# A change to a kernel

A Trainium2 kernel in raw Bass. Each change is traced through the code before it is run; then its result is given, and at the end why.

## The inputs

From the reference program:

~~~python
kernel_name = 'mk_adaln_attn_ffn_d1_seqx_r8_e2ea29'
~~~

The reference program's inputs, by name, type and shape:

~~~text
x: float32 [8, 128, 128]
fside_BxSxS_0: float32 [8, 128, 128]
itok_B_18_1004: int32 [8]
condB_tauraws: float32 [8]
cond_256: float32 [8, 32]
condB_bn2: float32 [8]
cond_1024: float32 [8, 128]
L0_cond_Wq: float32 [128, 128]
L0_cond_bq: float32 [128]
L0_cond_Wk: float32 [128, 128]
L0_cond_bk: float32 [128]
L0_cond_Wv: float32 [128, 128]
L0_cond_bv: float32 [128]
L0_cond_Wo: float32 [128, 128]
L0_cond_bo: float32 [128]
L0_cond_b_prev: float32 [1, 1, 128]
L0_cond_b_self: float32 [1, 1, 128]
L0_attn_wq: float32 [128, 128]
L0_attn_wkv: float32 [256, 128]
L0_attn_wo: float32 [128, 128]
L0_attn_gamma: float32 [128]
L0_attn_beta: float32 [128]
L0_cond2_tau_ctx: float32 []
L0_cond2_Wg: float32 [128, 256]
L0_cond2_bg: float32 [128]
L0_cond2_Wn1: float32 [32, 128]
L0_cond2_bn1: float32 [32]
L0_cond2_Wsoma: float32 [128, 128]
L0_cond2_bsoma: float32 [128]
L0_cond2_Wtemp: float32 [128, 128]
L0_cond2_btemp: float32 [128]
L0_cond2_Wout: float32 [128, 128]
L0_cond2_gamma: float32 [128]
L0_cond2_beta: float32 [128]
L0_ffn_W1: float32 [8, 128, 512]
L0_ffn_b1: float32 [8, 512]
L0_ffn_W2: float32 [8, 512, 128]
L0_ffn_b2: float32 [8, 128]
L0_ffn_Wr: float32 [128, 8]
L0_ffn_br: float32 [8]
~~~

## The kernel

This version passes the check below. Parts that the changes do not touch are left out, as marked.

~~~python
from contextlib import ExitStack
import concourse.bass as bass
from concourse import mybir
ALU = mybir.AluOpType
ACT = mybir.ActivationFunctionType
AX = mybir.AxisListType
F32 = mybir.dt.float32
BF16 = mybir.dt.bfloat16
I32 = mybir.dt.int32
U32 = mybir.dt.uint32
def fused_layer(nc, A, out):
    NB, T, D = A["x"].shape
    H = 16
    DH = D // H
    G = H // 4
    HALF = NB // 2
    HT = HALF * T
    NT = NB * T
    WINDOW = 16
    NE, _, FF = A["L0_ffn_W1"].shape
    FC = FF // 128
    ND = A["cond_1024"].shape[0]
    NH1 = A["cond_256"].shape[1]
    TILES = NT // 128 + NE - 1
    SCALE = float(DH) ** -0.5
    MASKED = -1.0e30
# ... lines 27 to 30 left out
    KROWS = 96
    R0 = KROWS - NPROD
    RMASK = R0 - 1
    ctx = ExitStack()
    with ctx:
        sb = lambda name, shape, dt=F32: ctx.enter_context(nc.sbuf_tensor("t_" + name, shape, dt))
        sem = lambda name: ctx.enter_context(nc.semaphore(name))
# ... lines 38 to 44 stand in the diff
        pos_row = sb("pos_row", [1, NB, T])
        len_i = sb("len_i", [1, NB], I32)
# ... lines 47 to 55 left out
        ROW = 2 * D + 2
        GATE, TOKEN = 2 * D, 2 * D + 1
        rows = sb("rows", [128, NB, ROW])
        z, x1 = rows[:, :, 0:D], rows[:, :, D:2 * D]
        s2_tok = rows[:].rearrange("p b c -> p (b c)")[:, 0:NB * D].rearrange("p (b c) -> p b c", b=NB)
# ... lines 61 to 65 left out
        Qs_all = sb("Qs", [128, 2, H, HT], BF16)
        Ks_all = sb("Ks", [128, 2, H, HT], BF16)
        Qs, Ks = Qs_all[0:KROWS], Ks_all[0:KROWS]
# ... lines 69 to 73 left out
        s_self = sb("s_self", [128, NB, H])
        mx = sb("mx", [128, NB, H])
# ... lines 76 to 82 stand in the diff
        wv = sb("wv", [128, 2, D])
        attn = sb("attn", [128, 2, D])
# ... lines 85 to 99 left out
        wn2_raw = sb("wn2_raw", [ND, NH1])
        wC = sb("wC", [128, 6, D])
        wn1T = sb("wn1T", [128, NH1])
        wn2T = sb("wn2T", [NH1, ND])
        bg_bc = sb("bg_bc", [128, D])
        bn2_bc = sb("bn2_bc", [128, ND])
        blend = sb("blend", [128, ND, D])
        bl_small = sb("bl_small", [128, D])
        tau = sb("tau", [128, ND + 1])
        tau2 = sb("tau2", [128, ND + 1])
        diff = sb("diff", [128, 128])
        ema = sb("ema", [128, ND + 1, 128])
# ... lines 112 to 114 left out
        ctxT = s2T
        mod = sb("mod", [128, NB, ND])
# ... lines 117 to 124 stand in the diff
        cand = sb("cand", [128, NB, NE])
        emin = sb("emin", [128, NB])
        onehotb = sb("onehotb", [128, 2 * NB, NE], BF16)
        gexp = sb("gexp", [128, NB, NE])
# ... lines 129 to 131 left out
        cmp = sb("cmp", [128, NE, NB])
        tiles_e = sb("tiles_e", [128, NE])
        tri8 = sb("tri8", [128, NE, NE])
        incl = sb("incl", [128, NE])
        excl = sb("excl", [128, NE])
        slotf = sb("slotf", [128, NB])
        slot = sb("slot", [128, NB], U32)
        tile_no = sb("tile_no", [1, TILES])
        tmap_c = sb("tmap_c", [1, TILES, NE])
        tmap_f = sb("tmap_f", [1, TILES])
        tmap = sb("tmap", [1, TILES], I32)
        zsT = sb("zsT", [128, 2, 128])
        empty_row = sb("empty_row", [128, ROW])
        flat = lambda buf, pattern: buf[:].rearrange(pattern)
        q_room = flat(Qs_all, "p a h t -> p (a h t)").bitcast(F32)
        k_room = flat(Ks_all, "p a h t -> p (a h t)").bitcast(F32)
        v_room = flat(v_pad, "p b h e -> p (b h e)")
        t_room = flat(tokA, "p b a c -> p (b a c)")
        cut3 = lambda room, at, n, m: room[:, at:at + n * m].rearrange("p (n m) -> p n m", n=n)
        Gb = q_room[:, 0:2 * ND * D].rearrange("p (k d c) -> p k d c", k=2, d=ND)
        at = 2 * ND * D
        gateT, h1T, zT = (q_room[:, at + i * NT:at + (i + 1) * NT] for i in range(3))
# ... lines 154 to 174 stand in the diff
        LAG_PVTR, LAG_OUT = 8, 11
# ... lines 176 to 182 stand in the diff
        order = [("trS2_0", 6), ("trX_0", 7), ("bcols", 0), ("bbc", 1), ("qT_0", 2), ("kT_0", 3), ("trS2_1", 4),
                 ("trX_1", 5), ("qT_1", 0), ("kT_1", 1)]
        order += [(f"tok_{b}", 6 + b % 2) for b in range(HALF)] + [("vp_0", 2)]
        alternating = [f"tok_{b}" for b in range(HALF, NB)] + ["vp_1"]
        for t in range(TURNS):
            if t % G == 2:
                alternating += {1: ["wB"], 2: ["wO"], 3: ["wC1"], 4: ["wC2"]}.get(t // G, [])
            alternating += [f"{name}_{half}" for half in handoff(t, QK) for name in ("bq", "bk")]
            alternating += [f"bv_{half}" for half in handoff(t, VW)]
            for lag, name in ((LAG_PVTR, "pvtr"), (LAG_OUT, "attnT")):
                u = t - lag
                if 0 <= u < UNITS and u % G == G - 1:
                    alternating += [f"{name}_{u // G}"]
            alternating += [f"y0T_{half}" for half in handoff(t, Y0)]
            u = t - WINDOW_AT - LAG_WOUT
# ... lines 198 to 205 left out
        for name, bank in order:
# ... lines 207 to 211 left out
        def job_wait_free(eng, name):
            bank, n = job[name]
            if n:
                eng.wait_ge(misc_read[bank], n)
        def job_full(ins, name):
            ins.then_inc(misc_full[job[name][0]], 1)
        def job_wait_full(eng, name):
            eng.wait_ge(misc_full[job[name][0]], job[name][1] + 1)
        def job_read(ins, name):
            ins.then_inc(misc_read[job[name][0]], 1)
# ... lines 222 to 234 left out
        s2_full, s2_read = sem("s2_full"), sem("s2_read")
        pv_full, pv_read = sem("pv_full"), sem("pv_read")
        pv_done = sem("pv_done")
# ... lines 238 to 242 left out
        dve_step = sem("dve_step")
# ... lines 244 to 247 left out
        rest_ready = sem("rest_ready")
        mid_ready = sem("mid_ready")
# ... lines 250 to 256 stand in the diff
        x1_ready, xb_ready = sem("x1_ready"), sem("xb_ready")
        band_ready = sem("band_ready")
# ... lines 259 to 266 left out
        lgm_sub, gexp_ready, onehot_ready, slot_ready, tmap_ready = sem("lgm_sub"), sem("gexp_ready"), sem("onehot_ready"), sem("slot_ready"), sem("tmap_ready")
        b_split, b_out = sem("b_split"), sem("b_out")
        z_zeroed, z_out = sem("z_zeroed"), sem("z_out")
        zs_in = [sem(f"zs_in{i}") for i in range(3)]
# ... lines 271 to 277 stand in the diff
        half_of = lambda b: b // HALF
        bc_mid = lambda ap, n: ap.unsqueeze(1).broadcast_to([ap.shape[0], n, ap.shape[1]])
# ... lines 280 to 282 left out
        def _(sp):
            col = lambda a: a.rearrange("(p o) -> p o", o=1)
            sp.dma_start(s2_tok[:], A["fside_BxSxS_0"].rearrange("b s c -> s b c")).then_inc(ld_s2, 16)
            sp.dma_start(x_tok[:], A["x"].rearrange("b s c -> s b c")).then_inc(ld_x, 16)
            for i, n in enumerate(("q", "k")):
                sp.dma_start(wqkv[:, i, :], A[f"L0_cond_W{n}"]).then_inc(ld_wa, 16)
                sp.dma_start(bqkv_bc[:, i, :], A[f"L0_cond_b{n}"].partition_broadcast(128)).then_inc(ld_wa, 16)
            sp.dma_start(cols[:, BPREV:BPREV + 1], A["L0_cond_b_prev"].rearrange("a b c -> c (a b)")).then_inc(ld_cols, 16)
            sp.dma_start(cols[:, BSELF:BSELF + 1], A["L0_cond_b_self"].rearrange("a b c -> c (a b)")).then_inc(ld_cols, 16)
            sp.dma_start(len_i[:], A["itok_B_18_1004"].rearrange("(o b) -> o b", o=1)).then_inc(ld_len, 16)
            sp.dma_start(wqkv[:, 2, :], A["L0_cond_Wv"]).then_inc(ld_wv, 16)
            sp.dma_start(bqkv_bc[:, 2, :], A["L0_cond_bv"].partition_broadcast(128)).then_inc(ld_wv, 16)
            sp.dma_start(wo[:], A["L0_cond_Wo"]).then_inc(ld_wb, 16)
            sp.dma_start(w_raw[:, 0, :], A["L0_attn_wq"]).then_inc(ld_wb, 16)
            sp.dma_start(w_raw[:, 1:3, :], A["L0_attn_wkv"].rearrange("(a p) c -> p a c", a=2)).then_inc(ld_wb, 16)
            sp.dma_start(wo_raw[:], A["L0_attn_wo"]).then_inc(ld_wb, 16)
            sp.dma_start(bo_bc[:], A["L0_cond_bo"].partition_broadcast(128)).then_inc(ld_wb, 16)
            sp.dma_start(cols[:, BO:BO + 1], col(A["L0_cond_bo"])).then_inc(ld_wb, 16)
            sp.dma_start(tau[:, 0:1], A["L0_cond2_tau_ctx"].partition_broadcast(128)).then_inc(ld_tau, 16)
            sp.dma_start(tau[:, 1:], A["condB_tauraws"].partition_broadcast(128)).then_inc(ld_tau, 16)
            sp.dma_start(blend[:], A["cond_1024"].partition_broadcast(128)).then_inc(ld_blend, 16)
            def constant_rows(half):
                row = mask_row[:, half * HALF:half * HALF + HALF, :].rearrange("o b t -> o (b t)")
                sp.dma_start(Ks[RMASK:R0, half], bc_mid(row, H)).then_inc(rows_in[half], 16)
                sp.dma_start(Qs[RMASK:R0, half], bc_mid(ones_row[:, 0:HT], H)).then_inc(rows_in[half], 16)
            def stack_up(att, half):
                n = 2 * att + half
                for part in range(3):
                    for which, stack in enumerate((Qs, Ks)):
# ... lines 312 to 321 left out
            stack_up(0, 0)
            sp.wait_ge(stack_zero, 4)
# ... lines 324 to 331 stand in the diff
            for i, n in enumerate(("Wsoma", "Wtemp", "Wout")):
# ... lines 333 to 338 stand in the diff
            sp.dma_start(cols[:, BSOMA:BSOMA + 1], col(A["L0_cond2_bsoma"])).then_inc(ld_c, 16)
            sp.dma_start(cols[:, BTEMP:BTEMP + 1], col(A["L0_cond2_btemp"])).then_inc(ld_c, 16)
            sp.dma_start(cols[0:NH1, BN1:BN1 + 1], col(A["L0_cond2_bn1"])).then_inc(ld_c, 16)
            sp.dma_start(wr[:], A["L0_ffn_Wr"]).then_inc(ld_c, 16)
            sp.wait_ge(tile_zero, 1)
            sp.dma_start(z_dram.rearrange("(i p) c -> p i c", p=128), bc_mid(empty_row[:], TILES)).then_inc(z_zeroed, 16)
            sp.wait_ge(b_split, 3)
            sp.dma_start(b_dram.rearrange("q e f -> e q f"), b_parts[:]).then_inc(b_out, 16)
            for half in range(2):
                sp.wait_ge(s2_full, G * HALF * (half + 1))
                sp.dma_start(Qs[RMASK:R0, half], bc_mid(ones_row[:, HT:2 * HT], H)).then_inc(stack_in[half], 16)
# ... lines 350 to 352 left out
            sp.dma_start(b_rows[0:3], b_dram).then_inc(ld_brow, 16)
            sp.wait_ge(sb_full, G * NB)
# ... lines 355 to 364 stand in the diff
            steps = [0]
            def link(ins):
                steps[0] += 1
                ins.then_inc(pool_step, 1)
                pool.wait_ge(pool_step, steps[0])
            link(pool.memset(ident[:], 1.0))
            zero_rows = lambda stack, half: pool.memset(stack[0:64, half].bitcast(F32), 0.0).then_inc(stack_zero, 1)
            pool.affine_select(ident[:], ident[:], pattern=[[1, 128]], compare_op=ALU.is_equal, fill=0.0,
                               base=0, channel_multiplier=-1).then_inc(consts_ready, 1)
            link(pool.memset(ones_row[:, HT:2 * HT], 0.0))
            pool.memset(ones_row[:, 0:HT], 1.0).then_inc(row_ready, 1)
            pool.iota(pos_row[:], pattern=[[0, NB], [1, T]], base=0, channel_multiplier=0,
                      allow_small_or_imprecise_dtypes=True).then_inc(pool_pos, 1)
            pool.wait_ge(consts_ready, 1)
            pool.tensor_copy(identb[:], ident[:]).then_inc(consts_ready, 1)
            zero_rows(Qs, 0)
            zero_rows(Ks, 0)
            def zero_values(half):
                bs = slice(half * HALF, half * HALF + HALF)
# ... lines 384 to 386 left out
            zero_rows(Qs, 1)
            zero_rows(Ks, 1)
            zero_values(1)
            link(pool.iota(diff[:], pattern=[[1, 128]], base=0, channel_multiplier=-1,
# ... lines 391 to 393 left out
            pool.iota(empty_row[:, TOKEN:TOKEN + 1].bitcast(I32), pattern=[[0, 1]], base=NT, channel_multiplier=1)\
                .then_inc(tile_zero, 1)
# ... lines 396 to 406 stand in the diff
            link(pool.tensor_tensor(bl_small[:], blend[:, 0, :], blend[:, 1, :], ALU.add))
            for d in range(2, ND - 1):
                link(pool.tensor_tensor(bl_small[:], bl_small[:], blend[:, d, :], ALU.add))
# ... lines 410 to 416 stand in the diff
            pool.tensor_copy(b_parts[:, 1, :], b_rest[:]).then_inc(b_split, 1)
            pool.wait_ge(b_split, 2)
            pool.tensor_tensor(b_parts[:, 2, :], b_rest[:], b_parts[:, 1, :], ALU.subtract).then_inc(b_split, 1)
            pool.wait_ge(ema_exp, 1)
            pool.affine_select(ema[:], ema[:], pattern=[[0, ND + 1], [1, 128]], compare_op=ALU.is_ge,
                               fill=0.0, base=0, channel_multiplier=-1).then_inc(ema_ready, 1)
            pool.wait_ge(ld_g1, 32)
            job_wait_full(pool, "trX_1")
            pool.tensor_tensor(xb[:], x_tok[:], bc_mid(beta1[:], NB), ALU.add).then_inc(xb_ready, 1)
            link(pool.memset(onehotb[:, 0:NB], 0.0))
            link(pool.memset(onesb[:], 1.0))
            link(pool.affine_select(trib[:], onesb[:], pattern=[[1, 128]], compare_op=ALU.is_gt, fill=0.0,
                                    base=0, channel_multiplier=-1))
            link(pool.iota(em8[:], pattern=[[1, NE]], base=-NE, channel_multiplier=0,
# ... lines 431 to 436 left out
            pool.affine_select(tri8[:], tri8[:], pattern=[[1, NE], [-1, NE]], compare_op=ALU.is_gt, fill=0.0,
                               base=0, channel_multiplier=0).then_inc(rank_consts, 1)
# ... lines 439 to 444 left out
            pool.memset(b_rows[:], 0.0).then_inc(brow_zero, 1)
# ... lines 446 to 451 left out
            for b in range(NB):
# ... lines 453 to 457 left out
                ds = slice(ND - PD, ND)
# ... lines 459 to 468 left out
            for b in range(NB):
                pool.indirect_dma_start(out=z_dram, out_offset=bass.IndirectOffsetOnAxis(slot[:, b:b + 1], 0),
                                        in_=rows[:, b, :], in_offset=None).then_inc(z_out, 16)
# ... lines 472 to 477 left out
            pool.wait_ge(y_out, 16 * TILES)
        @block.tensor
        def _(pe):
# ... lines 481 to 497 left out
            def project_qk(half):
                cs = slice(half * HT, half * HT + HT)
# ... lines 500 to 511 left out
            def stacked(stack, b, h):
                return stack[:, half_of(b), h, (b % HALF) * T:(b % HALF + 1) * T]
# ... lines 514 to 528 left out
            def scores(b, g):
# ... lines 530 to 535 left out
                if u >= 2:
                    pe.wait_ge(s2_read, u - 1)
                for j in range(4):
                    h = 4 * g + j
                    o = S2B[u % 2][:, j * T:(j + 1) * T]
                    pe.matmul(o, stacked(Ks, b, h), stacked(Qs, b, h), start=True, stop=False)
                    m = pe.matmul(o, negm[:, b, h:h + 1].broadcast_to([128, 128]), identb[:], start=False, stop=True)
                m.then_inc(s2_full, 1)
            def values(b, g):
                u = b * G + g
                pe.wait_ge(s2_read, u + 1)
                if g == 0:
                    job_wait_read(pe, f"vp_{half_of(b)}")
                    if b >= 2:
# ... lines 550 to 556 stand in the diff
            def project_window_y(half):
                job_wait_read(pe, f"attnT_{half * HALF + HALF - 1}")
# ... lines 559 to 566 left out
            def weight_job(i):
# ... lines 568 to 570 left out
                if i == 2:
# ... lines 572 to 585 stand in the diff
            pe.wait_ge(ld_wa, 16 * 4)
            pe.wait_ge(ld_cols, 16 * 2)
            job_wait_free(pe, "bcols")
            for i, added in enumerate((BSELF, BPREV)):
                o = bank_of("bcols")[:, i:i + 1]
                pe.matmul(o, w_dh[:, i, :], cols[:, added:added + 1], start=True, stop=False)
                m = pe.matmul(o, b_dh[:, i, :], ident[0:1, 0:1], start=False, stop=True)
            job_full(m, "bcols")
# ... lines 594 to 601 left out
            def window_scores(b, g):
                u = b * G + g
# ... lines 604 to 610 stand in the diff
                    pe.wait_ge(sb_read, u - 3)
# ... lines 612 to 629 stand in the diff
                if b == 0:
# ... lines 631 to 634 left out
                pe.matmul(o, attnT[:, b * T:(b + 1) * T], wo[:], start=True, stop=False)
                for g in range(G):
                    m = pe.matmul(o, pv_sb[:, b % 2, g * T:(g + 1) * T], woT[:, g, :], start=False, stop=(g == G - 1))
                job_full(m, name)
            for t in range(TURNS):
                if t < UNITS:
# ... lines 641 to 687 left out
            def ema_front(half):
# ... lines 689 to 694 left out
                if half == 0:
                    job_wait_read(pe, "wC1")
                    job_wait_read(pe, "wC2")
# ... lines 698 to 706 left out
            def traces(b):
                pe.wait_ge(Gd_ready, b + 1)
                pe.wait_ge(Gp_ready, b + 1)
                if b == 0:
                    pe.wait_ge(sb_read, UNITS)
# ... lines 712 to 731 left out
            for half in range(2):
# ... lines 733 to 737 left out
                by_batch(f"lg_{half}", half, [tok(zT)], [wr[:]], NE)
# ... lines 739 to 741 left out
            bank = bank_of("rank")
            oh = onehotb[:].rearrange("p b e -> p (b e)")
            W = NB * NE
            pe.matmul(bank[:, 0:W], trib[:], oh[:, W:2 * W], start=True, stop=False)
            for k in range(1, NB):
                pe.matmul(bank[:, 0:W], onesb[:], oh[:, W - k * NE:2 * W - k * NE], start=False, stop=(k == NB - 1))
            for b in range(NB):
                m = pe.matmul(bank[:, W:W + NE], onesb[:], oh[:, W + b * NE:W + (b + 1) * NE], start=(b == 0),
# ... lines 750 to 798 stand in the diff
                job_wait_full(act, name)
# ... lines 800 to 803 left out
                bank = bank_of(name)
                add = {} if bias is None else {"bias": bias}
                act.activation(parts[:, n % 2, which, 0, :], bank[:, 0:HT], ACT.Identity, **add).then_inc(high_ready, 1)
                job_read(act.activation(qf[:, which, :], bank[:, 0:HT], ACT.Identity, **add), name)
            def split_middle(which, n):
                act.wait_ge(rest_ready, 2 * n + which + 1)
                act.copy(parts[:, n % 2, which, 1, :], rest[:, which, :]).then_inc(mid_ready, 1)
            job_wait_read(act, "bcols")
            for half in range(2):
                split_high(f"qT_{half}", 0, half, ecols[:, 0:1])
                split_high(f"kT_{half}", 1, half, ecols[:, 1:2])
                split_middle(0, half)
# ... lines 816 to 824 stand in the diff
                if half == 0:
                    act.wait_ge(ld_wb, 16 * 6)
                job_read(act.activation(y0T[:, half * HT:half * HT + HT], bank_of(name)[:, :], ACT.Identity,
                                        bias=cols[:, BO:BO + 1]), name)
# ... lines 829 to 831 left out
            def split_window_middle(half):
                split_middle(0, 2 + half)
# ... lines 834 to 841 stand in the diff
                    job_wait_full(act, f"y_{b-2}")
                else:
                    job_wait_full(act, f"pvtr_{NB-2+b}")
                act.copy(pv_sb[:, b % 2, :], PVB[b % 2][:, :]).then_inc(pv_read, 1)
            act.wait_ge(tau_abs, 1)
            act.activation(tau2[:], tau2[:], ACT.Exp, scale=-1.0).then_inc(tau_exp, 1)
            act.wait_ge(tau_exp, 1)
            act.activation(tau2[:], tau2[:], ACT.Ln, bias=1.0).then_inc(tau_exp, 1)
            for t in range(TURNS):
                if t >= G and t % G == 0 and t <= UNITS:
                    b = t // G - 1
                    act.wait_ge(sshift_ready, b + 1)
                    act.activation(w_self[:, b, :], sshift[:, b, :], ACT.Exp, scale=SCALE).then_inc(wself_ready, 1)
                u = t - LAG_SCORES
                if 0 <= u < UNITS:
                    weights_of(u)
                u = t - LAG_VALUES - 1
                if 0 <= u < UNITS and u % G == G - 1:
                    b = u // G
                    act.wait_ge(pv_done, G * (b + 1))
                    if b >= 2:
                        job_wait_full(act, f"pvtr_{b-2}")
                    act.copy(pv_sb[:, b % 2, :], PVB[b % 2][:, :]).then_inc(pv_read, 1)
# ... lines 865 to 872 left out
                if t == 2 * G:
                    act.wait_ge(blend_sub, 1)
                    act.activation(blend[:], blend[:], ACT.Exp).then_inc(blend_exp, 1)
# ... lines 876 to 896 left out
            def front(half):
# ... lines 898 to 903 left out
                job_read(act.activation(cut(h1T, half), bank_of(name)[0:NH1, :], ACT.Gelu,
                                        bias=cols[0:NH1, BN1:BN1 + 1]), name)
                name = f"soma_{half}"
                job_wait_full(act, name)
                job_read(act.activation(cut(somaT, half), bank_of(name)[:, :], ACT.Gelu,
                                        bias=cols[:, BSOMA:BSOMA + 1]), name)
                bs = slice(half * HALF, half * HALF + HALF)
                job_wait_read(act, f"gate_{half}")
                act.activation(wgate[:, bs, :], wgate[:, bs, :], ACT.Sigmoid).then_inc(gate_sig, 1)
                job_wait_read(act, f"mod_{half}")
                act.activation(mod[:, bs, :], mod[:, bs, :], ACT.Sigmoid).then_inc(mod_sig, 1)
            def back(half):
                act.wait_ge(G_used, HALF * (half + 1))
                act.copy(cut(tempT, half), ps[half][:, :]).then_inc(ema_read, 1)
                name = f"tg_{half}"
                job_wait_full(act, name)
                job_read(act.activation(cut(gateT, half), bank_of(name)[:, :], ACT.Sigmoid,
                                        bias=cols[:, BTEMP:BTEMP + 1]), name)
# ... lines 922 to 927 left out
            for half in range(2):
# ... lines 929 to 946 stand in the diff
            def link(ins, s=dve_step):
                counts[id(s)] = counts.get(id(s), 0) + 1
                ins.then_inc(s, 1)
                dve.wait_ge(s, counts[id(s)])
            def link_job(ins, name):
                job_read(ins, name)
                job_wait_read(dve, name)
            def evac_transposes(name, dst):
                job_wait_full(dve, name)
                job_read(dve.tensor_copy(dst, bank_of(name)[:, 0:HT]), name)
# ... lines 957 to 1050 left out
            def weight_copies(i):
# ... lines 1052 to 1056 left out
                if i == 1:
                    job_wait_full(dve, "wB")
                    bank = bank_of("wB")
                    hd, dh = "p (h d) -> p h d", "p (d h) -> p h d"
                    kv = bank[:, 128:384].rearrange("p (h e) -> p h e", e=2 * DH)
                    dve.tensor_copy(wB[:, 0, :].rearrange(dh, d=DH), bank[:, 0:128].rearrange(hd, d=DH))
                    dve.tensor_copy(wB[:, 1, :].rearrange(dh, d=DH), kv[:, :, 0:DH])
                    link_job(dve.tensor_copy(wB[:, 2, :].rearrange(hd, d=DH), kv[:, :, DH:]), "wB")
                if i == 2:
                    job_wait_full(dve, "wO")
                    link_job(dve.tensor_copy(woT[:].rearrange("p g c -> p (g c)"), bank_of("wO")[:, :]), "wO")
                if i == 3:
                    job_wait_full(dve, "wC1")
                    link_job(dve.tensor_copy(wC[:, 0:4, :].rearrange("p g c -> p (g c)"), bank_of("wC1")[:, :]), "wC1")
                if i == 4:
                    dve.wait_ge(blend_sum, 1)
                    dve.reciprocal(bl_small[:], bl_small[:]).then_inc(blend_inv, 1)
                    job_wait_full(dve, "wC2")
# ... lines 1075 to 1081 stand in the diff
                dve.wait_ge(pv_done, G * HALF * (half + 1))
                for i in range(HALF):
                    m = dve.tensor_copy(v_pad[:, half * HALF + i, :, 0:DH],
                                        bank_of(name)[:, i * D:(i + 1) * D].rearrange("p (h d) -> p h d", d=DH))
                job_read(m, name)
# ... lines 1087 to 1090 left out
            def norm_half(n, buf, half, gamma, into, addend, done):
                bs = slice(half * HALF, half * HALF + HALF)
                dve.wait_ge(rstd_ready, n + 1)
                for b in range(half * HALF, half * HALF + HALF):
                    m = dve.tensor_scalar(buf[:, b, :], buf[:, b, :], mv[:, b, 0:1], rstd[:, b:b + 1],
                                          ALU.subtract, ALU.mult)
                link(m)
                link(dve.tensor_tensor(buf[:, bs, :], buf[:, bs, :], bc_mid(gamma[:], HALF), ALU.mult))
                link(dve.tensor_tensor(into[:, bs, :], buf[:, bs, :], addend, ALU.add), done)
            def residual(b):
# ... lines 1101 to 1105 left out
                link_job(dve.tensor_tensor(x1[:, b, :], bank_of(name)[:, 0:D], bo_bc[:], ALU.add), name)
                statistics(x1[:, b, :], b, b)
# ... lines 1108 to 1114 stand in the diff
                        shift(t // G)
                if t in (2, 3, 4, 5):
# ... lines 1117 to 1147 left out
            def gated_inputs(half):
                bs = slice(half * HALF, half * HALF + HALF)
                dve.wait_ge(gate_sig, half + 1)
                dve.tensor_tensor(wgate[:, bs, :], wgate[:, bs, :], x1[:, bs, :], ALU.mult).then_inc(gated_ready, 1)
# ... lines 1152 to 1164 left out
            def gated_soma(half):
                cs = slice(half * HT, half * HT + HT)
                job_wait_read(dve, f"tg_{half}")
                job_wait_read(dve, f"soma_{half}")
                dve.tensor_tensor(gateT[:, cs], gateT[:, cs], somaT[:, cs], ALU.mult).then_inc(sg_ready, 1)
# ... lines 1170 to 1199 left out
            dve.tensor_tensor(gexp[:], lg[:], bc_last(lgm[:], NE), ALU.subtract).then_inc(lgm_sub, 1)
# ... lines 1201 to 1204 left out
            dve.tensor_tensor(onehot, cand[:], bc_last(emin[:], NE), ALU.is_equal).then_inc(onehot_ready, 1)
            dve.wait_ge(gexp_ready, 1)
            link(dve.tensor_reduce(gsum[:], gexp[:], AX.X, ALU.add))
            dve.reciprocal(rows[:, :, GATE], gsum[:]).then_inc(gate_ready, 1)
            job_wait_full(dve, "rank")
            bank = bank_of("rank")
            W = NB * NE
            link(dve.tensor_tensor(cmp[:], bc_last(bank[:, W:W + NE], NB), bc_mid(k128[:], NE), ALU.is_gt))
            link(dve.tensor_reduce(tiles_e[:], cmp[:], AX.X, ALU.add))
            link(dve.tensor_tensor(cmp[:], tri8[:], bc_mid(tiles_e[:], NE), ALU.mult))
            link(dve.tensor_reduce(excl[:], cmp[:], AX.X, ALU.add))
            link_job(dve.scalar_tensor_tensor(cand[:], bc_mid(excl[:], NB), 128.0,
                                              bank[:, 0:W].rearrange("p (b e) -> p b e", e=NE), ALU.mult, ALU.add), "rank")
            link(dve.tensor_tensor(cand[:], cand[:], onehot, ALU.mult))
            link(dve.tensor_reduce(slotf[:], cand[:], AX.X, ALU.add))
            dve.tensor_copy(slot[:], slotf[:]).then_inc(slot_ready, 1)
            link(dve.tensor_tensor(incl[:], excl[:], tiles_e[:], ALU.add))
# ... lines 1222 to 1236 stand in the diff
_OUTS = [((8, 128, 128), "float32")]
def kernel(**inputs):
# ... lines 1239 to 1255 left out
~~~

## The check

Each version is built for the chip and then run in the instruction-level simulator with its race detector on. The run must end, and the outputs must be finite and agree with the reference within bounds. A version can fail by a data race, a semaphore race, a deadlock, NaN or inf, wrong values, a read of memory that it has not written, or a refusal by the build. The simulator fills memory that was never written with NaN and refuses most reads of bytes that still belong to an earlier tile.

## Change 1, to the kernel above

~~~diff
--- before.py
+++ after.py
@@ -38,7 +38,7 @@
         dram = lambda name, shape, dt=F32: nc.dram_tensor(name, shape, dt).ap()
         ident = sb("ident", [128, 128])
         identb = sb("identb", [128, 128], BF16)
-        bandb = sb("bandb", [128, 128], BF16)
+        band = sb("band", [128, 128])
         onesb = sb("onesb", [128, 128], BF16)
         ones_row = sb("ones_row", [1, NT], BF16)
         mask_row = sb("mask_row", [1, NB, T], BF16)
@@ -76,7 +76,7 @@
         negm = sb("negm", [128, NB, H], BF16)
         sshift = sb("sshift", [128, NB, H])
         w_self = sb("w_self", [128, NB, H])
-        P = sb("P", [128, 3, 512])
+        P = sb("P", [128, 4, 512])
         pv_sb = sb("pv_sb", [128, 2, 512])
         den = sb("den", [128, 2, H])
         rden = sb("rden", [128, 2, H])
@@ -117,8 +117,11 @@
         tempT = attnT
         somaT = y0T
         wr = sb("wr", [128, NE])
+        b1_raw = sb("b1_raw", [NE * FC, 128])
+        b1T = sb("b1T", [128, NE, FC])
+        b1_tile = sb("b1_tile", [128, 2, FC])
         br_bc = sb("br_bc", [128, NE])
-        b_parts = sb("b_parts", [NE, 3, FF + D], BF16)
+        b_parts = sb("b_parts", [NE, 3, D], BF16)
         lg = sb("lg", [128, NB, NE])
         lgm = sb("lgm", [128, NB])
         em8 = sb("em8", [128, NE])
@@ -154,21 +157,23 @@
         h1T = h1T[0:NH1]
         at += 3 * NT
         o_sb = cut3(q_room, at, NB, D)
-        hs = cut3(q_room, at + NB * D, 2, FF)
         zs = cut3(q_room, 0, TILES, ROW)
         W1 = cut3(k_room, 0, NE, FF)
         W2 = k_room[:, NE * FF:NE * (FF + FC * D)].rearrange("p (e k d) -> p e k d", e=NE, k=FC)
         wgate = cut3(v_room, 0, NB, D)
         hsT = cut3(v_room, NB * D, 2, FF)
         ys = cut3(v_room, NB * D + 2 * FF, TILES, D)
-        b_rows = t_room.bitcast(BF16)[0:KROWS, 0:NE * (FF + D)].rearrange("p (e f) -> p e f", e=NE)
-        b_raw = flat(rows, "p b c -> p (b c)")[0:NE, 0:FF + D]
-        b_rest = flat(rows, "p b c -> p (b c)")[0:NE, FF + D:2 * (FF + D)]
+        b_rows = t_room.bitcast(BF16)[0:KROWS, 0:NE * D].rearrange("p (e f) -> p e f", e=NE)
+        W1_tile = cut3(t_room, NE * D // 2, 2, FF)
+        b_raw = flat(rows, "p b c -> p (b c)")[0:NE, 0:D]
+        b_rest = flat(rows, "p b c -> p (b c)")[0:NE, D:2 * D]
         xb = x_tok
-        b_dram = dram("b_dram", (3, NE, FF + D), BF16)
+        b_dram = dram("b_dram", (3, NE, D), BF16)
         z_dram = dram("z_dram", (TILES * 128, ROW))
         ps = [ctx.enter_context(nc.psum_tensor(f"ps{i}", [128, 512], F32)) for i in range(8)]
         S1B, S2B, PVB = ps[0:2], ps[2:4], ps[4:6]
+        ZS_CUTS = (0, 2, 7, TILES)
+        zs_part = lambda i: sum(i >= c for c in ZS_CUTS[1:])
         UNITS = G * NB
         PD = 1
         LAG_SCORES, LAG_VALUES = 5, 6
@@ -176,7 +181,7 @@
         Y0, QK, VW = 1, 2, 5
         HANDOFF = [half * HALF * G + HALF * G - 1 + LAG_OUT for half in range(2)]
         WINDOW_AT = UNITS + LAG_VALUES
-        LAG_WVALUES, LAG_WOUT = 2, 5
+        LAG_WVALUES, LAG_WOUT = 3, 6
         TURNS = WINDOW_AT + UNITS + LAG_WOUT
         def handoff(t, step):
             return [half for half in range(2) if t == HANDOFF[half] + step]
@@ -250,7 +255,7 @@
         mask_row_ready = sem("mask_row_ready")
         ld_wb, ld_wcr, ld_c, ld_f, ld_brow = sem("ld_wb"), sem("ld_wcr"), sem("ld_c"), sem("ld_f"), sem("ld_brow")
         ld_tau, ld_braw, ld_g1, ld_blend = sem("ld_tau"), sem("ld_braw"), sem("ld_g1"), sem("ld_blend")
-        sb_full, sb_read = sem("sb_full"), sem("sb_read")
+        sb_full, sb_read, masked = sem("sb_full"), sem("sb_read"), sem("window_masked")
         wo_padded = sem("wo_padded")
         stats_ready = sem("stats_ready")
         mv_ready, rstd_ready = sem("mv_ready"), sem("rstd_ready")
@@ -271,7 +276,7 @@
         brow_zero, tile_zero = sem("brow_zero"), sem("tile_zero")
         a_full, a_read = sem("zT_full"), sem("zT_read")
         h_full, h_read = sem("h_full"), sem("h_read")
-        t_full, t_read = sem("hT_full"), sem("hT_read")
+        w1_ready = sem("w1_ready")
         y_full, y_read = sem("y_full"), sem("y_read")
         y_out, gate_ready, token_no = sem("y_out"), sem("gate_ready"), sem("token_no")
         rank_consts = sem("rank_consts")
@@ -324,8 +329,7 @@
             constant_rows(1)
             stack_up(0, 1)
             job_wait_read(sp, "trS2_1")
-            sp.dma_start(b_raw[:, 0:FF], A["L0_ffn_b1"]).then_inc(ld_braw, 16)
-            sp.dma_start(b_raw[:, FF:], A["L0_ffn_b2"]).then_inc(ld_braw, 16)
+            sp.dma_start(b_raw, A["L0_ffn_b2"]).then_inc(ld_braw, 16)
             sp.dma_start(gamma1[:], A["L0_attn_gamma"].partition_broadcast(128)).then_inc(ld_g1, 16)
             sp.dma_start(beta1[:], A["L0_attn_beta"].partition_broadcast(128)).then_inc(ld_g1, 16)
             sp.dma_start(wc_raw[:, 0:2, :], A["L0_cond2_Wg"].rearrange("e (a c) -> e a c", a=2)).then_inc(ld_wcr, 16)
@@ -333,6 +337,7 @@
                 sp.dma_start(wc_raw[:, 2 + i, :], A[f"L0_cond2_{n}"]).then_inc(ld_wcr, 16)
             sp.dma_start(wn1_raw[:], A["L0_cond2_Wn1"]).then_inc(ld_wcr, 16)
             sp.dma_start(wn2_raw[:], A["cond_256"]).then_inc(ld_wcr, 16)
+            sp.dma_start(b1_raw[:], A["L0_ffn_b1"].rearrange("e (c p) -> (e c) p", p=128)).then_inc(ld_wcr, 16)
             for dst, n in ((bg_bc, "L0_cond2_bg"), (bn2_bc, "condB_bn2"), (gamma2, "L0_cond2_gamma"),
                            (beta2, "L0_cond2_beta"), (br_bc, "L0_ffn_br")):
                 sp.dma_start(dst[:], A[n].partition_broadcast(128)).then_inc(ld_c, 16)
@@ -355,10 +360,9 @@
             sp.dma_start(W1[:], A["L0_ffn_W1"].rearrange("e d f -> d e f")).then_inc(ld_f, 16)
             sp.dma_start(W2[:], A["L0_ffn_W2"].rearrange("e (k p) d -> p e k d", p=128)).then_inc(ld_f, 16)
             sp.wait_ge(z_out, 16 * NB)
-            third = TILES // 3
             for k in range(3):
-                sp.dma_start(zs[:, k * third:(k + 1) * third, :],
-                             z_dram[k * third * 128:(k + 1) * third * 128].rearrange("(i p) c -> p i c", p=128))\
+                a, z_ = ZS_CUTS[k], ZS_CUTS[k + 1]
+                sp.dma_start(zs[:, a:z_, :], z_dram[a * 128:z_ * 128].rearrange("(i p) c -> p i c", p=128))\
                     .then_inc(zs_in[k], 16)
         @block.gpsimd
         def _(pool):
@@ -396,11 +400,11 @@
             link(pool.memset(wo_rp[:], 0.0))
             pool.wait_ge(ld_wb, 16 * 6)
             pool.tensor_copy(wo_rp[:, :, 0:DH], wo_raw[:].rearrange("p (h d) -> p h d", d=DH)).then_inc(wo_padded, 1)
-            link(pool.memset(bandb[:], 0.0))
-            link(pool.affine_select(bandb[:], bandb[:], pattern=[[1, 128]], compare_op=ALU.is_ge,
-                                    fill=MASKED, base=-1, channel_multiplier=-1))
-            pool.affine_select(bandb[:], bandb[:], pattern=[[-1, 128]], compare_op=ALU.is_ge,
-                               fill=MASKED, base=WINDOW, channel_multiplier=1).then_inc(band_ready, 1)
+            link(pool.memset(band[:], 1.0))
+            link(pool.affine_select(band[:], band[:], pattern=[[1, 128]], compare_op=ALU.is_ge,
+                                    fill=0.0, base=-1, channel_multiplier=-1))
+            pool.affine_select(band[:], band[:], pattern=[[-1, 128]], compare_op=ALU.is_ge,
+                               fill=0.0, base=WINDOW, channel_multiplier=1).then_inc(band_ready, 1)
             pool.wait_ge(blend_max, 1)
             pool.tensor_tensor(blend[:], blend[:], bc_mid(bl_small[:], ND), ALU.subtract).then_inc(blend_sub, 1)
             pool.wait_ge(blend_exp, 1)
@@ -410,7 +414,7 @@
             pool.tensor_tensor(bl_small[:], bl_small[:], blend[:, ND - 1, :], ALU.add).then_inc(blend_sum, 1)
             pool.wait_ge(blend_inv, 1)
             pool.tensor_tensor(blend[:], blend[:], bc_mid(bl_small[:], ND), ALU.mult).then_inc(blend_ready, 1)
-            pool.wait_ge(ld_braw, 32)
+            pool.wait_ge(ld_braw, 16)
             pool.tensor_copy(b_parts[:, 0, :], b_raw[:]).then_inc(b_split, 1)
             pool.wait_ge(b_split, 1)
             link(pool.tensor_tensor(b_rest[:], b_raw[:], b_parts[:, 0, :], ALU.subtract))
@@ -550,7 +554,7 @@
                         pe.wait_ge(pv_read, b - 1)
                 for j in range(4):
                     m = pe.matmul(PVB[b % 2][32 * j:32 * j + 32, g * T:(g + 1) * T], v_pad[:, b, 4 * g + j, :],
-                                  P[:, u % 3, j * T:(j + 1) * T], start=True, stop=True)
+                                  P[:, u % 4, j * T:(j + 1) * T], start=True, stop=True)
                 m.then_inc(pv_done, 1)
             def wide(name, lhsT, rhs):
                 dense(name, lhsT, rhs, HT)
@@ -572,14 +576,15 @@
                     pe.wait_ge(wo_padded, 1)
                     transposes("wO", lambda k: wo_rp[:, 4 * k:4 * k + 4, :].rearrange("p a b -> p (a b)"), 4)
                 if i == 3:
-                    pe.wait_ge(ld_wcr, 16 * 6)
+                    pe.wait_ge(ld_wcr, 16 * 7)
                     transposes("wC1", lambda k: wc_raw[:, k, :], 4)
                 if i == 4:
                     job_wait_free(pe, "wC2")
                     bank = bank_of("wC2")
                     pe.transpose(bank[:, 0:128], wc_raw[:, 4, :], ident[:])
                     pe.transpose(bank[:, 128:128 + NH1], wn1_raw[:], ident[0:NH1, 0:NH1])
-                    job_full(pe.transpose(bank[0:NH1, 160:160 + ND], wn2_raw[:], ident[0:ND, 0:ND]), "wC2")
+                    pe.transpose(bank[0:NH1, 160:160 + ND], wn2_raw[:], ident[0:ND, 0:ND])
+                    job_full(pe.transpose(bank[:, 256:256 + NE * FC], b1_raw[:], ident[0:NE * FC, 0:NE * FC]), "wC2")
             transpose_inputs(0)
             pe.wait_ge(wdh_ready, 4)
             project_qk(0)
@@ -604,7 +609,6 @@
                 if u == 0:
                     pe.wait_ge(s1_read, G * NB)
                     pe.wait_ge(s2_read, G * NB)
-                    pe.wait_ge(band_ready, 1)
                 if b % HALF == 0 and g == 0:
                     pe.wait_ge(stack_in[half_of(b)], 16 * (4 * NSLOT + 1))
                 if u >= 4:
@@ -612,18 +616,17 @@
                 bank = ps[u % 4]
                 for j in range(4):
                     h = 4 * g + j
-                    pe.matmul(bank[:, j * T:(j + 1) * T], stacked(Ks, b, h), stacked(Qs, b, h), start=True, stop=False)
-                    m = pe.matmul(bank[:, j * T:(j + 1) * T], identb[:], bandb[:], start=False, stop=True)
+                    m = pe.matmul(bank[:, j * T:(j + 1) * T], stacked(Ks, b, h), stacked(Qs, b, h), start=True, stop=True)
                 m.then_inc(sb_full, 1)
             def window_values(b, g):
                 u = b * G + g
-                pe.wait_ge(sb_read, u + 1)
+                pe.wait_ge(masked, u + 1)
                 if g == 0:
                     job_wait_read(pe, f"bv_{half_of(b)}")
                     pe.wait_ge(pv_read, NB + b - 1)
                 for j in range(4):
                     m = pe.matmul(PVB[b % 2][32 * j:32 * j + 32, g * T:(g + 1) * T], v_pad[:, b, 4 * g + j, :],
-                                  P[:, (UNITS + u) % 3, j * T:(j + 1) * T], start=True, stop=True)
+                                  P[:, (UNITS + u) % 4, j * T:(j + 1) * T], start=True, stop=True)
                 m.then_inc(pv_done, 1)
             def window_out(b):
                 pe.wait_ge(pv_read, NB + b + 1)
@@ -750,49 +753,39 @@
                               stop=(b == NB - 1))
             job_full(m, "rank")
             pe.wait_ge(tmap_ready, 1)
-            pe.wait_ge(ld_f, 32)
             pe.wait_ge(ld_brow, 16)
             pe.wait_ge(ema_read, 2)
             job_wait_read(pe, "rank")
-            expert = {}
-            for i in range(TILES + 3):
+            for i in range(TILES + 2):
                 if i < TILES:
-                    pe.wait_ge(zs_in[i // (TILES // 3)], 16)
+                    pe.wait_ge(zs_in[zs_part(i)], 16)
                     if i >= 2:
                         pe.wait_ge(a_read, i - 1)
                     pe.transpose(ps[4 + i % 2][:, 0:128], zs[:, i, 0:D], ident[:]).then_inc(a_full, 1)
                 if 1 <= i <= TILES:
                     n = i - 1
-                    e = pe.value_load(tmap[0:1, n:n + 1], min_val=0, max_val=NE - 1)
-                    expert[n] = e
                     pe.wait_ge(a_read, n + 1)
+                    pe.wait_ge(w1_ready, n + 1)
                     if n >= 2:
                         pe.wait_ge(h_read, n - 1)
-                    pe.matmul(ps[n % 2][:, :], zsT[:, n % 2, :], W1[:, bass.ds(e, 1), :].rearrange("p a f -> p (a f)"),
-                              start=True, stop=False)
-                    pe.matmul(ps[n % 2][:, :], onesb[0:KROWS, :], b_rows[:, bass.ds(e, 1), 0:FF].rearrange("p a f -> p (a f)"),
-                              start=False, stop=True).then_inc(h_full, 1)
-                if 2 <= i <= TILES + 1:
+                    for c in range(FC):
+                        m = pe.matmul(ps[n % 2][:, c * 128:(c + 1) * 128], W1_tile[:, n % 2, c * 128:(c + 1) * 128],
+                                      zsT[:, n % 2, :], start=True, stop=True)
+                    m.then_inc(h_full, 1)
+                if i >= 2:
                     n = i - 2
+                    e = pe.value_load(tmap[0:1, n:n + 1], min_val=0, max_val=NE - 1)
                     pe.wait_ge(h_read, n + 1)
-                    if n >= 2:
-                        pe.wait_ge(t_read, n - 1)
-                    for c in range(FC):
-                        m = pe.transpose(ps[2 + n % 2][:, c * 128:(c + 1) * 128], hs[:, n % 2, c * 128:(c + 1) * 128],
-                                         ident[:])
-                    m.then_inc(t_full, 1)
-                if i >= 3:
-                    n = i - 3
-                    e = expert[n]
-                    pe.wait_ge(t_read, n + 1)
                     if n >= 2:
                         pe.wait_ge(y_read, n - 1)
                     o = ps[6 + n % 2][:, 0:D]
+                    pe.matmul(o, onesb[0:KROWS, :], b_rows[:, bass.ds(e, 1), :].rearrange("p a f -> p (a f)"),
+                              start=True, stop=False)
                     for c in range(FC):
-                        pe.matmul(o, hsT[:, n % 2, c * 128:(c + 1) * 128],
-                                  W2[:, bass.ds(e, 1), c, :].rearrange("p a f -> p (a f)"), start=(c == 0), stop=False)
-                    pe.matmul(o, onesb[0:KROWS, :], b_rows[:, bass.ds(e, 1), FF:].rearrange("p a f -> p (a f)"),
-                              start=False, stop=True).then_inc(y_full, 1)
+                        m = pe.matmul(o, hsT[:, n % 2, c * 128:(c + 1) * 128],
+                                      W2[:, bass.ds(e, 1), c, :].rearrange("p a f -> p (a f)"), start=False,
+                                      stop=(c == FC - 1))
+                    m.then_inc(y_full, 1)
         @block.scalar
         def _(act):
             def split_high(name, which, n, bias=None):
@@ -816,9 +809,9 @@
                 split_middle(1, half)
             def weights_of(u):
                 act.wait_ge(s2_full, u + 1)
-                if u >= 3:
-                    act.wait_ge(pv_done, u - 2)
-                act.activation(P[:, u % 3, :], S2B[u % 2][:, :], ACT.Exp, scale=SCALE).then_inc(s2_read, 1)
+                if u >= 4:
+                    act.wait_ge(pv_done, u - 3)
+                act.activation(P[:, u % 4, :], S2B[u % 2][:, :], ACT.Exp, scale=SCALE).then_inc(s2_read, 1)
             def evac_y0T(half):
                 name = f"y0T_{half}"
                 job_wait_full(act, name)
@@ -834,8 +827,8 @@
                 split_middle(1, 2 + half)
             def window_weights(u):
                 act.wait_ge(sb_full, u + 1)
-                act.wait_ge(pv_done, UNITS + u - 2)
-                act.activation(P[:, (UNITS + u) % 3, :], ps[u % 4][:, :], ACT.Sigmoid, scale=SCALE).then_inc(sb_read, 1)
+                act.wait_ge(pv_done, UNITS + u - 3)
+                act.activation(P[:, (UNITS + u) % 4, :], ps[u % 4][:, :], ACT.Sigmoid, scale=SCALE).then_inc(sb_read, 1)
             def window_pv(b):
                 act.wait_ge(pv_done, G * (NB + b + 1))
                 if b >= 2:
@@ -929,18 +922,14 @@
                 evac(f"zT_{half}", cut(zT, half))
             act.wait_ge(lgm_sub, 1)
             act.activation(gexp[:], gexp[:], ACT.Exp).then_inc(gexp_ready, 1)
-            for i in range(TILES + 1):
-                if i < TILES:
-                    act.wait_ge(a_full, i + 1)
-                    if i >= 2:
-                        act.wait_ge(h_full, i - 1)
-                    act.copy(zsT[:, i % 2, :], ps[4 + i % 2][:, 0:128]).then_inc(a_read, 1)
-                if i >= 1:
-                    n = i - 1
-                    act.wait_ge(h_full, n + 1)
-                    if n >= 2:
-                        act.wait_ge(t_full, n - 1)
-                    act.activation(hs[:, n % 2, :], ps[n % 2][:, :], ACT.Gelu).then_inc(h_read, 1)
+            for n in range(TILES):
+                act.wait_ge(h_full, n + 1)
+                if n >= 2:
+                    act.wait_ge(y_full, n - 1)
+                for c in range(FC):
+                    cs = slice(c * 128, (c + 1) * 128)
+                    m = act.activation(hsT[:, n % 2, cs], ps[n % 2][:, cs], ACT.Gelu, bias=b1_tile[:, n % 2, c:c + 1])
+                m.then_inc(h_read, 1)
         @block.vector
         def _(dve):
             counts = {}
@@ -1075,7 +1064,8 @@
                     bank = bank_of("wC2")
                     dve.tensor_copy(wC[:, 4, :], bank[:, 0:128])
                     dve.tensor_copy(wn1T[:], bank[:, 128:128 + NH1])
-                    link_job(dve.tensor_copy(wn2T[:], bank[0:NH1, 160:160 + ND]), "wC2")
+                    dve.tensor_copy(wn2T[:], bank[0:NH1, 160:160 + ND])
+                    job_read(dve.tensor_copy(b1T[:].rearrange("p e c -> p (e c)"), bank[:, 256:256 + NE * FC]), "wC2")
             def window_v(half):
                 name = f"bv_{half}"
                 job_wait_full(dve, name)
@@ -1108,7 +1098,16 @@
                 if b == HALF - 1 or b == NB - 1:
                     half = half_of(b)
                     norm_half(half, x1, half, gamma1, x1, xb[:, half * HALF:half * HALF + HALF, :], x1_ready)
+            def window_mask(u):
+                if u == 0:
+                    dve.wait_ge(band_ready, 1)
+                dve.wait_ge(sb_read, u + 1)
+                weights = P[:, (UNITS + u) % 4, :].rearrange("p (j t) -> p j t", j=4)
+                dve.tensor_tensor(weights, weights, bc_mid(band[:], 4), ALU.mult).then_inc(masked, 1)
             for t in range(TURNS + 1):
+                u = t - WINDOW_AT - 1
+                if 0 <= u < UNITS:
+                    window_mask(u)
                 if t < UNITS:
                     row_max(t // G, t % G)
                     if t % G == G - 1:
@@ -1222,15 +1221,19 @@
             link(dve.tensor_tensor(tmap_c[:], bc_mid(incl[0:1, :], TILES), bc_last(tile_no[:], NE), ALU.is_le))
             link(dve.tensor_reduce(tmap_f[:], tmap_c[:], AX.X, ALU.add))
             dve.tensor_scalar(tmap[:], tmap_f[:], float(NE - 1), None, ALU.min).then_inc(tmap_ready, 1)
-            for i in range(2, TILES + 3):
-                if i < TILES + 2:
+            dve.wait_ge(ld_f, 32)
+            for i in range(TILES + 2):
+                if i < TILES:
+                    e = dve.value_load(tmap[0:1, i:i + 1], min_val=0, max_val=NE - 1)
+                    if i >= 2:
+                        dve.wait_ge(h_read, i - 1)
+                    dve.tensor_copy(b1_tile[:, i % 2, :], b1T[:, bass.ds(e, 1), :].rearrange("p a f -> p (a f)"))
+                    dve.tensor_copy(W1_tile[:, i % 2, :], W1[:, bass.ds(e, 1), :].rearrange("p a f -> p (a f)"))\
+                        .then_inc(w1_ready, 1)
+                    dve.wait_ge(a_full, i + 1)
+                    dve.tensor_copy(zsT[:, i % 2, :], ps[4 + i % 2][:, 0:128]).then_inc(a_read, 1)
+                if i >= 2:
                     n = i - 2
-                    dve.wait_ge(t_full, n + 1)
-                    if n >= 2:
-                        dve.wait_ge(y_full, n - 1)
-                    dve.tensor_copy(hsT[:, n % 2, :], ps[2 + n % 2][:, :]).then_inc(t_read, 1)
-                if i >= 3:
-                    n = i - 3
                     dve.wait_ge(y_full, n + 1)
                     dve.scalar_tensor_tensor(ys[:, n, :], ps[6 + n % 2][:, 0:D], zs[:, n, GATE:GATE + 1],
                                              zs[:, n, D:2 * D], ALU.mult, ALU.add).then_inc(y_read, 1)
~~~

### Trace

1. Hunks in order.
 - bf16 `bandb` becomes fp32 `band`.
 - `P` goes from three to four 512-wide slots.
 - `b1_raw`, `b1T`, `b1_tile` are new, and `b_parts` shrinks to D.
 - `hs` is removed. `W1_tile` is placed in `t_room` behind a smaller `b_rows`. `b_raw`, `b_rest`, `b_dram` shrink to D.
 - `ZS_CUTS` is (0, 2, 7, TILES) with `zs_part`. The window lags become 3 and 6.
 - Semaphore `masked` is added, and `w1_ready` replaces `t_full`/`t_read`.
 - SP: one `ld_braw` load, a seventh `ld_wcr` load, uneven zs loads.
 - Pool: the band is built as 0/1, and the `ld_braw` wait becomes 16.
 - PE: P index mod 4, wait 16*7, a fourth transpose in "wC2", no band matmul, `masked` wait, new expert loop.
 - ACT: P guards moved by one, and the expert loop is only a biased Gelu into `hsT`.
 - DVE: `b1T` copy, `window_mask`, and an expert loop with `value_load`, the W1 and b1 copies and the zsT copy.

2. P ring. ACT writes slot `(UNITS + u) % 4` after `pv_done >= UNITS + u - 3`. The slot's previous user is unit UNITS+u-4, whose completion makes the count UNITS+u-3. In the first phase u=4 waits for 1, which is unit 0. The guards match four slots.

3. Window mask. With u=0, DVE waits `band_ready >= 1` and `sb_read >= 1`, multiplies the slot by `band` and increments `masked`. PE waits `masked >= u+1` before using P. `sb_read` is carried by the activation that writes P, so DVE's in-place multiply follows it. The band keeps 1 where column-partition-1 >= 0 and WINDOW-column+partition >= 0, the same predicates as before. Sigmoid of a large negative value is 0, so multiplying by 0 gives the same weights.

4. Does the mask cause a deadlock? DVE turn WINDOW_AT+u+1 waits for window weight u, which needs window values u-4 issued by PE at WINDOW_AT+u-1. That is an earlier turn. ACT's turn line for `window_weights` is left out, so this is settled only for the printed waits; no cycle shows in them.

5. b1. `b1_raw` is [NE*FC, 128] with row e*FC+c. Its transpose fills columns 256 to 256+NE*FC of bank "wC2", beyond 160+ND. `ld_wcr` counts Wg, three matrices, Wn1, Wn2 and b1: seven loads, matching 16*7. The copy to `b1T` keeps e-major order. `job_read` now sits without a link, but `b1T` is read only after the whole EMA and router chain. PE waits for "wC2" to be read in `ema_front`, and DVE later waits for results of that chain, which orders the copy.

6. Biases for y. `ld_braw` gets one load of 16 and Pool waits 16. `b_rows` is NE*D bf16, i.e. NE*D/2 fp32 columns, and `W1_tile` starts exactly there. With FF=512 it needs 1024 further columns. Formerly `b_rows` took NE*(FF+D)/2, so the new end NE*D/2 + 2*FF does not exceed the old one when NE >= 4. The naming `tri8` points to NE=8: 1536 against 2560. It fits.

7. Operand shapes in the expert loop. `W1_tile[:, ..c..]` is [D, 128] stationary and `zsT` is [D, tokens] moving, so the result is [f, token] per chunk in a 512-column bank. The bias `b1_tile[:, n%2, c:c+1]` is per f. The result is already hsT for `matmul(o, hsT chunk, W2 chunk)`. The bias matmul is now first with start=True and the rest accumulate. The values are right if the expert index is right.

8. Expert loop hazards. At i=2, DVE waits `h_read >= 1`. ACT has then finished tile 0, so `b1_tile[0]` is free, and its `h_full` wait means PE is done with `W1_tile[0]` and `zsT[0]`. PE reuses ps[0] for n=2 after `h_read >= 1`, and ps[4] after `a_read >= 1`. ACT reuses `hsT[0]` after `y_full >= 1`. At the last tile 14 (TILES=15) the same differences hold. The removed PE `ld_f` wait is inherited: `w1_ready` comes from DVE after `ld_f >= 32`, and W2's matmuls come behind it.

9. Progress: PE trip 0 posts `a_full` 1, and DVE trip 0 gives `w1_ready` 1 and `a_read` 1. PE trip 1 transposes tile 1 and posts `h_full` 1, and ACT posts `h_read` 1. PE trip 2 gives y 0. DVE trip 2 needs `h_read` 1, `a_full` 3, then `y_full` 1. All are posted by PE work whose waits are already met. No cycle. The zs cuts: tiles 0-1, 2-6 and 7-14 map through `zs_part` to 0, 1, 2.

10. The tile map on DVE. The printed sequence is `dve.tensor_scalar(tmap[:], tmap_f[:], ..., ALU.min).then_inc(tmap_ready, 1)`, then `dve.wait_ge(ld_f, 32)`, then at i=0 `e = dve.value_load(tmap[0:1, i:i + 1], ...)`. Is the load ordered behind the write of tmap? PE has `pe.wait_ge(tmap_ready, 1)`, but DVE has no wait on `tmap_ready`. The increment is on the write, and the next `h_read` wait on DVE is only at i=2.

11. Does `ld_f` order it instead? Its DMAs are issued by SP after `sb_full >= G*NB` and what surrounds it in the window phase. SP's loads in the printed text do not wait on `tmap_ready`, so the count may reach 32 long before the map is written. The Trainium skill's page on VectorE states that the drain does not make a same-engine read-after-write safe without a semaphore. A `value_load` is moreover a sequencer-side register load, and the sequencer can run ahead of instructions merely dispatched to the engine. The code itself uses `link(...)` for dependent DVE pairs such as `tmap_c` to `tmap_f`, but not here. The write and the read of `tmap[0, 0]` are unordered, and so is the read of `tmap[0, 1]` at i=1, since no wait there follows from the tmap write except through PE's later progress.

12. Could PE progress order the i=0 read? PE's `a_full` comes after `tmap_ready`, but DVE waits for it only after the `value_load`. So the first read stays open.

13. Ranking. The unordered `tmap` write and read on DVE exist on every schedule, because no semaphore path joins them. A stale index, unwritten bytes or wrong experts would be consequences, but the race detector meets the unordered pair first. The other new accesses close. The forecast is a data race on `tmap` between `tensor_scalar` and the first `value_load` on the vector engine.

Verdict before the run: it fails with a data race (chance of passing: 8 in 100).

### Result

The version failed with a data race.

~~~text
RaceCondition: Single-core race (core 0)
READ(t_tmap) without proper synchronization with prior op WRITE(t_tmap) which is DVE instruction #351, but this READ is only synchronized with DVE instructions through #350.
Prior Instruction I-3907 : DVE TensorScalarPtr wait:S[dve_step]>=37 out=[dt.int32@t_tmap_set:[[15, 1], [1, 15]]] in=[dt.float32@t_tmap_f_set:[[15, 1], [1, 15]], 7] op0=AluOpType.min reverse0=False op1=AluOpType.bypass reverse1=False apply_transpose=False is_tensor_scalar_addr=False is_scalar_tensor_tensor=False is_tensor_tensor_scan=False negate_second_output=False  update:S[tmap_ready]++1
Current Instruction I-3910 : DVE TensorLoad wait:S[ld_f]>=32 out=[R[DVE_tmp_load_t_tmap_3909]] in=[dt.int32@t_tmap_set:[[15, 1], [1, 1]]] 
~~~

## Trying a fix

Steps 10 to 12 found this fault: DVE instruction #351 is the `tensor_scalar` that writes `tmap`, and the read is the first `value_load`, synchronized only through #350 because it waits on `ld_f` alone. A DVE wait for `tmap_ready` before the loop must cover every load.

~~~diff
--- before.py
+++ after.py
@@ -1222,4 +1222,5 @@
             link(dve.tensor_reduce(tmap_f[:], tmap_c[:], AX.X, ALU.add))
             dve.tensor_scalar(tmap[:], tmap_f[:], float(NE - 1), None, ALU.min).then_inc(tmap_ready, 1)
+            dve.wait_ge(tmap_ready, 1)
             dve.wait_ge(ld_f, 32)
             for i in range(TILES + 2):
~~~

The increment of `tmap_ready` sits on the write of `tmap` itself, so the new wait puts every DVE `value_load` behind it. The count stays 1 and the wait of PE is unchanged, so no deadlock is added. The remaining risk is a second fault in the expert loop that this race hid, such as `W1_tile` in `t_room` over older readers, the unlinked `b1T` copy, or the removed `h_full` wait ahead of the `zsT` copy. Chance of passing: 77 in 100.

The patched version passed the check.

The pass confirms that waiting for `tmap_ready` on DVE cures the race in the simulator, and the patched version was not run on a chip. "must cover every load" is too wide: only the load at i=0 was open, since from i=1 on `a_full` orders them behind PE's own wait for `tmap_ready`. The patch gives up no printed DVE work, and the same wait after `dve.wait_ge(ld_f, 32)` would serve as well.

## Why change 1 failed

The deciding rule is that order on the vector engine alone, without a semaphore wait or an explicit drain in between, does not place a read behind the write before it. The VectorE page of the Trainium skill states it, and its PSUM page adds that the sequencer waits only for the dispatch of earlier engine instructions. A chip could therefore load a stale expert index (not run).

Before the change PE did the first `value_load`, after its own `pe.wait_ge(tmap_ready, 1)`. The change moved that first read to DVE and left the wait behind.

The trace in hindsight. The forecast was right, and steps 10, 12 and 13 decided it: they name the pair of the message.

Step 11 is false in "and so is the read of `tmap[0, 1]` at i=1": at i=0 DVE waits `a_full >= 1`, and PE's first transpose follows `pe.wait_ge(tmap_ready, 1)`, so that read is ordered.

Step 9 is false in "All are posted by PE work": `h_read` is posted by ACT.

Step 4 rests on left-out turn lines. The patched version keeps the mask and the turn lags, so its pass settles that doubt for the simulator.

To carry over. When a change moves the first read of a buffer to the engine that wrote it, look before that read, above all for a register load, for a wait on the write's own semaphore or on an increment that is itself ordered after the write; a wait on an unrelated DMA does not order it.
